# A change to a kernel

A Trainium2 kernel in Tile. Each change is traced through the code before it is run; then its result is given, and at the end why.

## The inputs

From the reference program:

~~~python
kernel_name = 'mk_seq_preln_d1_jaxref_r8_6f34af'
~~~

The reference program's inputs, by name, type and shape:

~~~text
L0_attn_x: float32 [4, 512, 256]
L0_attn_W_in: float32 [256, 256]
L0_attn_b_in: float32 [256]
L0_attn_W_gx: float32 [8, 32, 16]
L0_attn_b_gx: float32 [8, 16]
L0_attn_W_ga: float32 [8, 32, 16]
L0_attn_b_ga: float32 [8, 16]
L0_attn_a_real: float32 [128]
L0_attn_a_imag: float32 [128]
L0_attn_W_out: float32 [256, 256]
L0_attn_b_out: float32 [256]
L0_ffn_gate_w: float32 [32, 256]
L0_ffn_w11: float32 [32, 128, 256]
L0_ffn_w33: float32 [32, 128, 256]
L0_ffn_w22: float32 [32, 256, 128]
L0_ffn_sw1: float32 [256, 256]
L0_ffn_sw2: float32 [256, 256]
L0_ffn_sw3: float32 [256, 256]
~~~

## The kernel

This version passes the check below.

~~~python
import math
from contextlib import ExitStack
import concourse.bass as bass
import concourse.tile as tile
from concourse import mybir
from concourse.masks import make_identity
from concourse._compat import with_exitstack
F32 = mybir.dt.float32
I32 = mybir.dt.int32
AF = mybir.ActivationFunctionType
ALU = mybir.AluOpType
AX = mybir.AxisListType
ET = mybir.EngineType
PSUM = bass.MemoryType.PSUM
DRAM = bass.MemoryType.DRAM
SYNC_DEP = mybir.DependencyInfo(mybir.DependencyClass.Sync, mybir.DependencyReason.DATA)
P = 128
B, T, D = 4, 512, 256
KC = D // P
E, INTER = 32, 128
NSH = 2
G, TOPK_G, TOPK = 8, 4, 6
EPG = E // G
ROUTE_SCALE = 2.5
NT = T // P
EC = 4
CH = 32
NCH = T // CH
LN_EPS = 1e-5
TWO_PI = 2.0 * math.pi
MAGIC = 1.5 * 2.0**23
C_BIN, C_BGX, C_BGA, C_AR, C_AI, C_BOUT, NVEC = 0, 2, 3, 4, 5, 6, 8
BPG = 4
NG = B // BPG
CAP = BPG * T
ROWS = E * CAP
NTILE = (TOPK * CAP - E) // P + E
NTILE += NTILE % 2
W_COL, D_COL, ROW = D, D + E, D + 2 * E
NPART = TOPK + 1
FAR = 1048576.0
@with_exitstack
def kernel_body(ctx, tc, x, w_in, w_gx, w_ga, vecs, w_out, gate, w11, w33, w22, sw1, sw3, sw2, out):
    nc = tc.nc
    V, A, PE, GP, SP = nc.vector, nc.scalar, nc.tensor, nc.gpsimd, nc.sync
    const = ctx.enter_context(tc.tile_pool(name="const", bufs=1))
    wts = ctx.enter_context(tc.tile_pool(name="wts", bufs=1))
    dram = ctx.enter_context(tc.tile_pool(name="dram", bufs=1, space=DRAM))
    stage = ctx.enter_context(ExitStack())
    tmp = stage.enter_context(tc.tile_pool(name="tmp", bufs=1))
    small = stage.enter_context(tc.tile_pool(name="small", bufs=1))
    ps_a = stage.enter_context(tc.tile_pool(name="ps_a", bufs=4, space=PSUM))
    ps_x = stage.enter_context(tc.tile_pool(name="ps_x", bufs=2, space=PSUM))
    ps_s = stage.enter_context(tc.tile_pool(name="ps_s", bufs=2, space=PSUM))
    def load_x(b):
        t = tmp.tile([P, KC, T], F32, tag="x", name=f"x_{b}", bufs=3)
        SP.dma_start(out=t, in_=x[:, b])
        return t
    xs = {0: load_x(0)}
    vec = const.tile([P, NVEC], F32, name="vec")
    SP.dma_start(out=vec, in_=vecs)
    bout = const.tile([1, D], F32, name="bout")
    SP.dma_start(out=bout.rearrange("o (c p) -> o c p", p=P), in_=vecs[:, C_BOUT:].rearrange("(o p) c -> o c p", o=1),
                 allow_slow_non_contiguous=True)
    win_sb = const.tile([P, KC, D], F32, name="win_sb")
    SP.dma_start(out=win_sb, in_=w_in.rearrange("(k p) m -> p k m", p=P))
    nh, hi, hj = w_gx.shape
    hpk = nh // KC
    gws = []
    for name, w in (("wgx_sb", w_gx), ("wga_sb", w_ga)):
        t = const.tile([P, KC, hpk * hj], F32, name=name)
        GP.memset(t, 0.0)
        wv = w.rearrange("(k h) i j -> h i k j", k=KC)
        for h in range(hpk):
            SP.dma_start(out=t[h * hi : (h + 1) * hi, :, h * hj : (h + 1) * hj], in_=wv[h])
        gws.append(t)
    wgx_sb, wga_sb = gws
    xs[1] = load_x(1)
    wout_sb = const.tile([P, KC, D], F32, name="wout_sb")
    SP.dma_start(out=wout_sb, in_=w_out.rearrange("(k p) m -> p k m", p=P))
    gate_sb = const.tile([P, KC, E], F32, name="gate_sb")
    SP.dma_start(out=gate_sb, in_=gate)
    s1 = wts.tile([P, NSH, KC, INTER], F32, name="s1")
    s3 = wts.tile([P, NSH, KC, INTER], F32, name="s3")
    s2 = wts.tile([P, NSH, D], F32, name="s2")
    for t, s in ((s1, sw1), (s3, sw3), (s2, sw2)):
        SP.dma_start(out=t, in_=s)
    ident = const.tile([P, P], F32, name="ident")
    make_identity(nc, ident)
    ones = const.tile([P, P], F32, name="ones")
    V.memset(ones, 1.0)
    def column(name, value):
        t = const.tile([P, 1], F32, name=name)
        V.memset(t, value)
        return t
    eps, magic, halfpi, one = column("eps", LN_EPS), column("magic", MAGIC), column("halfpi", math.pi / 2), column("one", 1.0)
    keep = const.tile([P, T], F32, name="keep")
    V.memset(keep, 1.0)
    V.memset(keep.rearrange("p (c s) -> p c s", s=CH)[:, :, 0:1], 0.0)
    minus = const.tile([P, P], F32, name="minus")
    V.memset(minus, -1.0)
    before = const.tile([P, P], F32, name="before")
    GP.affine_select(out=before, in_=minus, pattern=[[1, P]], compare_op=ALU.is_gt, fill=0.0, base=0, channel_multiplier=-1)
    part = const.tile([P, 1], F32, name="part")
    GP.iota(part, pattern=[[0, 1]], base=0, channel_multiplier=1, allow_small_or_imprecise_dtypes=True)
    enum = const.tile([P, E], F32, name="enum")
    GP.iota(enum, pattern=[[1, E]], base=0, channel_multiplier=0, allow_small_or_imprecise_dtypes=True)
    left = const.tile([1, NT, E], F32, name="left")
    GP.iota(left, pattern=[[0, NT], [-CAP, E]], base=ROWS, channel_multiplier=0, allow_small_or_imprecise_dtypes=True)
    grp = const.tile([P, NT, G + 8 - TOPK_G], F32, name="grp")
    V.memset(grp, -1.0)
    cand = const.tile([P, NT, E + 8 - TOPK], F32, name="cand")
    V.memset(cand, -100.0)
    xg = dram.tile([ROWS, ROW], F32, name="xg")
    zz = dram.tile([NPART * CAP, D], F32, name="zz")
    blank = const.tile([P, ROW], F32, name="blank")
    V.memset(blank, 0.0)
    V.memset(blank[:, D_COL:], FAR)
    fill = SP.dma_start(out=xg.rearrange("(e c) d -> c e d", c=CAP)[:P], in_=blank.unsqueeze(1).to_broadcast([P, E, ROW]))
    puts = []
    sums = []
    def unordered(inst, earlier, key):
        if earlier:
            tc.declare_no_dep(inst.ins, group=key, reason="rows are distinct")
        tc.add_to_no_dep_group(key, inst.ins)
        earlier.append(inst)
    def after(inst, others):
        for o in others:
            tc.add_manual_dep(inst.ins, o.ins.name, SYNC_DEP, reason="rows of a table")
    w13 = wts.tile([P, E, KC, 2, INTER], F32, name="w13")
    w2 = wts.tile([P, E, D], F32, name="w2")
    for c in range(E // EC):
        cut = slice(c * EC, (c + 1) * EC)
        for e in range(c * EC, (c + 1) * EC):
            SP.dma_start(out=w13[:, e, :, 0], in_=w11[:, e])
            SP.dma_start(out=w13[:, e, :, 1], in_=w33[:, e])
        SP.dma_start(out=w2[:, cut], in_=w22[:, cut])
    aim = const.tile([P, 1], F32, name="aim")
    V.tensor_scalar(aim, vec[:, C_AI : C_AI + 1], 1.0 / TWO_PI, None, ALU.mult)
    ar = vec[:, C_AR : C_AR + 1]
    sp_u = const.tile([P, 1], F32, name="sp_u")
    V.scalar_tensor_tensor(sp_u, ar, -1.0, ar, ALU.mult, ALU.max)
    A.activation(sp_u, sp_u, AF.Exp, scale=-1.0)
    sp_s = const.tile([P, 1], F32, name="sp_s")
    V.tensor_scalar(sp_s, sp_u, 2.0, None, ALU.add)
    V.reciprocal(sp_s, sp_s)
    V.tensor_mul(sp_s, sp_s, sp_u)
    sp_q = const.tile([P, 1], F32, name="sp_q")
    V.tensor_mul(sp_q, sp_s, sp_s)
    sp_p = const.tile([P, 1], F32, name="sp_p")
    V.memset(sp_p, 1.0 / 17.0)
    for n in (15, 13, 11, 9, 7, 5, 3, 1):
        V.tensor_scalar(sp_p, sp_p, sp_q, 1.0 / n, ALU.mult, ALU.add)
    V.tensor_mul(sp_p, sp_p, sp_s)
    sp_m = const.tile([P, 1], F32, name="sp_m")
    V.tensor_scalar(sp_m, ar, 0.0, None, ALU.max)
    V.scalar_tensor_tensor(sp_m, sp_p, 2.0, sp_m, ALU.mult, ALU.add)
    hlog = const.tile([P, 1], F32, name="hlog")
    V.tensor_scalar(hlog, sp_m, -4.0, None, ALU.mult)
    glog = const.tile([P, 1], F32, name="glog")
    V.tensor_scalar(glog, sp_m, -8.0, None, ALU.mult)
    wneg_sb = const.tile([P, D], F32, name="wneg_sb")
    V.tensor_scalar(wneg_sb, wout_sb[:, 0], -1.0, None, ALU.mult)
    tokens = const.tile([P, B, NT], F32, name="tokens")
    GP.iota(tokens, pattern=[[T, B], [P - TOPK * CAP, NT]], base=-CAP, channel_multiplier=1,
            allow_small_or_imprecise_dtypes=True)
    def layernorm(dst, src, b, which):
        st = small.tile([P, NT, 6], F32, tag=f"st{which}", name=f"st{which}_{b}")
        mv = small.tile([P, NT, 2], F32, tag=f"mv{which}", name=f"mv{which}_{b}")
        rstd = small.tile([P, NT], F32, tag=f"rstd{which}", name=f"rstd{which}_{b}")
        off = small.tile([P, NT], F32, tag=f"off{which}", name=f"off{which}_{b}")
        for j in range(NT):
            V.bn_stats(st[:, j], src[j])
            V.bn_aggr(mv[:, j], st[:, j])
        A.activation(rstd, mv[:, :, 1], AF.Sqrt, bias=eps)
        V.reciprocal(rstd, rstd)
        V.scalar_tensor_tensor(off, mv[:, :, 0], -1.0, rstd, ALU.mult, ALU.mult)
        for j in range(NT):
            A.activation(dst[j], src[j], AF.Identity, scale=rstd[:, j : j + 1], bias=off[:, j : j + 1])
    def to_features(dst, src, b, which):
        for k in range(KC):
            pt = ps_a.tile([P, T], F32, tag="a", name=f"pt{which}_{b}_{k}")
            for j in range(NT):
                PE.transpose(pt[:, j * P : (j + 1) * P], src[j][:, k * P : (k + 1) * P], ident)
            A.copy(dst[:, k], pt)
    def gates(b):
        xb = xs[b]
        src = []
        for q in range(NT // 2):
            pt = ps_a.tile([P, 2, D], F32, tag="a", name=f"px_{b}_{q}")
            for i in range(2):
                j = 2 * q + i
                for k in range(KC):
                    PE.transpose(pt[:, i, k * P : (k + 1) * P], xb[:, k, j * P : (j + 1) * P], ident)
                src.append(pt[:, i])
        xnt = tmp.tile([P, NT, D], F32, tag="xnt", name=f"xnt_{b}")
        layernorm([xnt[:, j] for j in range(NT)], src, b, 1)
        xn = tmp.tile([P, KC, T], F32, tag="xn", name=f"xn_{b}")
        to_features(xn, [xnt[:, j] for j in range(NT)], b, 1)
        xh = tmp.tile([P, KC + 1, T], F32, tag="xh", name=f"xh_{b}", bufs=2)
        for m in range(KC):
            ph = ps_a.tile([P, T], F32, tag="a", name=f"ph_{b}_{m}")
            for k in range(KC):
                PE.matmul(ph, win_sb[:, k, m * P : (m + 1) * P], xn[:, k], start=(k == 0), stop=(k == KC - 1))
            A.activation(xh[:, 1 + m], ph, AF.Identity, bias=vec[:, C_BIN + m : C_BIN + m + 1])
        gx = tmp.tile([P, T], F32, tag="gx", name=f"gx_{b}", bufs=2)
        ga = tmp.tile([P, T], F32, tag="ga", name=f"ga_{b}", bufs=2)
        for g, w, col in ((ga, wga_sb, C_BGA), (gx, wgx_sb, C_BGX)):
            pg = ps_a.tile([P, T], F32, tag="a", name=f"pg_{b}_{col}")
            half = w.shape[2]
            for k in range(KC):
                PE.matmul(pg[k * half : (k + 1) * half], w[:, k], xh[:, 1 + k], start=True, stop=True)
            A.activation(g, pg, AF.Sigmoid, bias=vec[:, col : col + 1])
        A.activation(xh[:, 0], xh[:, 2], AF.Copy, scale=-1.0)
        return xh, gx, ga
    def core(b, xh, gx, ga):
        def t512(tag):
            return tmp.tile([P, T], F32, tag=tag, name=f"{tag}_{b}")
        def two(v):
            return v.unsqueeze(1).to_broadcast([P, 2, T])
        def sincos(s, c, turns, sign):
            A.activation(c, turns, AF.Abs)
            A.activation(c, c, AF.Sin, scale=-TWO_PI, bias=halfpi)
            A.activation(s, turns, AF.Sin, scale=sign * TWO_PI)
        th, kk, s, c = t512("th"), t512("kk"), t512("s"), t512("c")
        A.activation(th, ga, AF.Copy, scale=aim)
        A.activation(kk, th, AF.Identity, bias=magic)
        V.scalar_tensor_tensor(th, kk, MAGIC, th, ALU.subtract, ALU.subtract)
        ph = t512("ph")
        V.tensor_tensor_scan(ph, keep, th, 0.0, ALU.mult, ALU.add)
        phc = ph.rearrange("p (c s) -> p c s", s=CH)
        ck = small.tile([P, NCH], F32, tag="ck", name=f"ck_{b}")
        cs = small.tile([P, NCH], F32, tag="cs", name=f"cs_{b}")
        co = small.tile([P, NCH + 1], F32, tag="co", name=f"co_{b}")
        V.tensor_copy(cs, phc[:, :, CH - 1])
        V.tensor_scalar(ck, cs, MAGIC, MAGIC, ALU.add, ALU.subtract)
        V.tensor_sub(cs, cs, ck)
        V.memset(co[:, 0:1], 0.0)
        V.tensor_tensor_scan(co[:, 1:], keep[:, 1 : NCH + 1], cs, 0.0, ALU.mult, ALU.add)
        V.tensor_tensor(phc, phc, co[:, :NCH].unsqueeze(2).to_broadcast([P, NCH, CH]), ALU.add)
        A.activation(kk, ph, AF.Identity, bias=magic)
        V.scalar_tensor_tensor(ph, kk, MAGIC, ph, ALU.subtract, ALU.subtract)
        sincos(s, c, th, -1.0)
        sphi, cphi = t512("sphi"), t512("cphi")
        sincos(sphi, cphi, ph, 1.0)
        u, p = kk, th
        A.activation(u, ga, AF.Tanh, scale=hlog)
        A.activation(p, ga, AF.Exp, scale=glog)
        V.scalar_tensor_tensor(u, p, 1.0, u, ALU.add, ALU.mult)
        mag = ga
        A.activation(mag, u, AF.Identity, bias=one)
        V.scalar_tensor_tensor(u, u, 2.0, u, ALU.add, ALU.mult)
        nsq = p
        A.activation(nsq, u, AF.Square)
        r = ph
        V.scalar_tensor_tensor(r, u, 1.0, s, ALU.add, ALU.mult)
        V.scalar_tensor_tensor(s, r, 4.0, s, ALU.mult, ALU.mult)
        V.tensor_mul(r, r, c)
        V.scalar_tensor_tensor(nsq, nsq, 1e-30, s, ALU.max, ALU.add)
        A.activation(nsq, nsq, AF.Sqrt)
        V.scalar_tensor_tensor(s, s, 0.5, u, ALU.mult, ALU.subtract)
        V.tensor_add(s, s, nsq)
        w = tmp.tile([P, 3, T], F32, tag="w", name=f"w_{b}")
        A.activation(w[:, 0], s, AF.Sqrt, scale=0.5)
        A.activation(c, s, AF.Abs_reciprocal_sqrt, scale=0.5)
        V.tensor_mul(r, r, c)
        V.tensor_mul(c, w[:, 0], c)
        V.scalar_tensor_tensor(w[:, 1], c, 2.0, r, ALU.subtract, ALU.mult)
        V.tensor_mul(w[:, :2], w[:, :2], two(gx))
        A.activation(w[:, 2], w[:, 0], AF.Copy, scale=-1.0)
        v = tmp.tile([P, 2, T], F32, tag="v", name=f"v_{b}")
        y = tmp.tile([P, 2, T], F32, tag="y", name=f"y_{b}")
        V.tensor_mul(v, w[:, :2], two(cphi))
        V.tensor_mul(w[:, 1:], w[:, 1:], two(sphi))
        V.tensor_add(v, v, w[:, 1:])
        V.tensor_mul(y, xh[:, 1:], two(v[:, 0]))
        V.tensor_mul(v, xh[:, :2], two(v[:, 1]))
        V.tensor_add(y, y, v)
        g = tmp.tile([P, 2, T], F32, tag="v", name=f"g_{b}")
        for i in range(2):
            V.tensor_tensor_scan(g[:, i], mag, y[:, i], 0.0, ALU.mult, ALU.add)
        hc = tmp.tile([P, 3, T], F32, tag="w", name=f"hc_{b}")[:, :2]
        hs = tmp.tile([P, 2, T], F32, tag="y", name=f"hs_{b}")
        V.tensor_mul(hc, g, two(cphi))
        V.tensor_mul(hs, g, two(sphi))
        return hc, hs
    count = const.tile([P, E], F32, name="count")
    V.memset(count, 0.0)
    def route(b, xn2, row):
        def sm(tag, *shape, dt=F32):
            return small.tile([P, *shape], dt, tag=tag, name=f"{tag}_{b}")
        pl = ps_a.tile([P, NT, E], F32, tag="a", name=f"pl_{b}")
        for t in range(NT):
            for k in range(KC):
                PE.matmul(pl[:, t], xn2[:, k, t * P : (t + 1) * P], gate_sb[:, k], start=(k == 0), stop=(k == KC - 1))
        sc = sm("sc", NT, E)
        A.activation(sc, pl, AF.Sigmoid)
        V.tensor_reduce(grp[:, :, :G], sc.rearrange("p t (g e) -> p t g e", e=EPG), AX.X, ALU.max)
        top = sm("top", NT, 8)
        for t in range(NT):
            V.max(out=top[:, t], in_=grp[:, t])
        V.memset(top[:, :, TOPK_G:], -1.0)
        grep = sm("grep", NT, G + 8 - TOPK_G)
        for t in range(NT):
            V.match_replace(out=grep[:, t], in_to_replace=top[:, t], in_values=grp[:, t], imm_value=2.0)
        gout = sm("gout", NT, G)
        V.tensor_scalar(gout, grep[:, :, :G], 2.0, -4.0, ALU.is_lt, ALU.mult)
        for t in range(NT):
            V.tensor_tensor(cand[:, t, :E].rearrange("p (g e) -> p g e", e=EPG), sc[:, t].rearrange("p (g e) -> p g e", e=EPG),
                            gout[:, t].unsqueeze(2).to_broadcast([P, G, EPG]), ALU.add)
        top2 = sm("top2", NT, 8)
        for t in range(NT):
            V.max(out=top2[:, t], in_=cand[:, t])
        den = sm("den", NT)
        V.tensor_reduce(den, top2[:, :, :TOPK], AX.X, ALU.add)
        V.memset(top2[:, :, TOPK:], -100.0)
        crep = sm("crep", NT, E + 8 - TOPK)
        for t in range(NT):
            V.match_replace(out=crep[:, t], in_to_replace=top2[:, t], in_values=cand[:, t], imm_value=-2.0)
        sel = sm("sel", NT, E)
        V.tensor_scalar(sel, crep[:, :, :E], -2.0, None, ALU.is_equal)
        pr = ps_a.tile([P, NT, E], F32, tag="a", name=f"pr_{b}")
        PE.matmul(pr, ones[:1], left, start=True, stop=False)
        PE.matmul(pr, minus, count.unsqueeze(1).to_broadcast([P, NT, E]), start=False, stop=False)
        for t in range(NT - 1):
            PE.matmul(pr[:, t + 1 :], minus, sel[:, t : t + 1].to_broadcast([P, NT - 1 - t, E]), start=False, stop=False)
        PE.matmul(pr, before, sel, start=False, stop=True)
        v = sm("v", NT, E)
        V.tensor_tensor(v, pr, sel, ALU.mult)
        tv = sm("tv", NT, 8)
        for t in range(NT):
            V.max(out=tv[:, t], in_=v[:, t])
        pos = small.tile([P, NT, 8], I32, tag="pos", name=f"pos_{b}", bufs=2)
        V.tensor_scalar(pos, tv, -1.0, float(ROWS), ALU.mult, ALU.add)
        w = sm("w", NT, E)
        V.reciprocal(den, den)
        V.scalar_tensor_tensor(w, crep[:, :, :E], -2.0, sc, ALU.is_equal, ALU.mult)
        V.tensor_tensor(row[:, :, W_COL:D_COL], w, den.unsqueeze(2).to_broadcast([P, NT, E]), ALU.mult)
        ki = sm("ki", NT, E)
        V.tensor_tensor_scan(ki.rearrange("p t e -> p (t e)"), ones, sel.rearrange("p t e -> p (t e)"), 0.0, ALU.mult, ALU.add)
        V.scalar_tensor_tensor(row[:, :, D_COL:], ki, float(CAP), tokens[:, b].unsqueeze(2).to_broadcast([P, NT, E]),
                               ALU.mult, ALU.add)
        for t in range(NT):
            for k in range(TOPK):
                i = GP.indirect_dma_start(
                    out=xg[:, :], out_offset=bass.IndirectOffsetOnAxis(ap=pos[:, t, k : k + 1], axis=0),
                    in_=row[:, t], in_offset=None, bounds_check=ROWS - 1, oob_is_err=False)
                unordered(i, puts, "puts")
                after(i, [fill])
        more = sm("more", E)
        V.tensor_reduce(more, sel.rearrange("p t e -> p e t"), AX.X, ALU.add)
        V.tensor_tensor(count, count, more, ALU.add)
    def rest(b, hc, hs):
        xb = xs.pop(b)
        x1 = [ps_x.tile([P, 2, D], F32, tag="x1", name=f"x1_{b}_{q}") for q in range(NT // 2)]
        outs = [x1[j // 2][:, j % 2] for j in range(NT)]
        for j in range(NT):
            cut = slice(j * P, (j + 1) * P)
            for k in range(KC):
                PE.matmul(outs[j][:, k * P : (k + 1) * P], xb[:, k, cut], ident, start=(j % 2 == 0 and k == 0), stop=False)
            PE.matmul(outs[j], ones[:1], bout, start=False, stop=False)
        for j in range(NT):
            cut = slice(j * P, (j + 1) * P)
            PE.matmul(outs[j], hc[:, 0, cut], wout_sb[:, 0], start=False, stop=False)
            PE.matmul(outs[j], hc[:, 1, cut], wout_sb[:, 1], start=False, stop=False)
            PE.matmul(outs[j], hs[:, 0, cut], wout_sb[:, 1], start=False, stop=False)
            PE.matmul(outs[j], hs[:, 1, cut], wneg_sb, start=False, stop=(j % 2 == 1))
        row = tmp.tile([P, NT, ROW], F32, tag="row", name=f"row_{b}", bufs=2)
        layernorm([row[:, j, :D] for j in range(NT)], outs, b, 2)
        o = tmp.tile([P, NT, D], F32, tag="xnt", name=f"xs_{b}")
        for q in range(NT // 2):
            A.copy(o[:, 2 * q : 2 * q + 2], x1[q])
        xn2 = tmp.tile([P, KC, T], F32, tag="xn2", name=f"xn2_{b}")
        to_features(xn2, [row[:, j, :D] for j in range(NT)], b, 2)
        route(b, xn2, row)
        a = tmp.tile([P, NSH, T], F32, tag="xn", name=f"sa_{b}")
        for i in range(NSH):
            pg = ps_s.tile([P, T], F32, tag="gu", name=f"sg_{b}_{i}")
            pu = ps_s.tile([P, T], F32, tag="gu", name=f"su_{b}_{i}")
            for dst, w in ((pg, s1), (pu, s3)):
                for k in range(KC):
                    PE.matmul(dst, w[:, i, k], xn2[:, k], start=(k == 0), stop=(k == KC - 1))
            A.activation(a[:, i], pg, AF.Silu)
            V.tensor_tensor(a[:, i], pu, a[:, i], ALU.mult)
        for q in range(NT // 2):
            py = ps_x.tile([P, 2, D], F32, tag="x1", name=f"sy_{b}_{q}")
            PE.matmul(py, ident, o[:, 2 * q : 2 * q + 2], start=True, stop=False)
            for i in range(2):
                j = 2 * q + i
                for k in range(NSH):
                    PE.matmul(py[:, i], a[:, k, j * P : (j + 1) * P], s2[:, k], start=False, stop=(i == 1 and k == NSH - 1))
            A.copy(o[:, 2 * q : 2 * q + 2], py)
        at = TOPK * CAP + b * T
        SP.dma_start(out=zz[at : at + T].rearrange("(j p) d -> p j d", p=P), in_=o)
    def tables():
        def sm(tag, *shape, dt=F32):
            return const.tile([P, *shape], dt, name=tag)
        pc = ps_a.tile([P, E], F32, tag="a", name="pc")
        PE.matmul(pc, ones, count, start=True, stop=True)
        n, nt, cum, base = sm("tn", E), sm("tnt", E), sm("tcum", E), sm("tbase", E)
        V.tensor_copy(n, pc)
        V.tensor_scalar(nt, n, 1.0 / P, (P - 1) / (2.0 * P), ALU.mult, ALU.add)
        V.tensor_scalar(nt, nt, MAGIC, MAGIC, ALU.add, ALU.subtract)
        V.tensor_tensor_scan(cum, ones[:, :E], nt, 0.0, ALU.mult, ALU.add)
        V.tensor_sub(base, cum, nt)
        le, ec = sm("tle", E), sm("tec", 1)
        V.tensor_scalar(le, cum, part, 0.0, ALU.is_le, ALU.add, accum_out=ec)
        V.tensor_scalar(ec, ec, float(E - 1), None, ALU.min)
        oh, jk, bt, nn = sm("toh", E), sm("tjk", E), sm("tbt", 1), sm("tnn", 1)
        V.scalar_tensor_tensor(jk, enum, ec, base, ALU.is_equal, ALU.mult, accum_out=bt)
        V.scalar_tensor_tensor(oh, enum, ec, n, ALU.is_equal, ALU.mult, accum_out=nn)
        off, lim, col = sm("toff", 1), sm("tlim", 1), sm("tcol", 3)
        V.tensor_sub(off, part, bt)
        V.tensor_scalar(off, off, float(P), None, ALU.mult)
        V.tensor_scalar(lim, nn, float(-P), 0.0, ALU.add, ALU.max)
        V.tensor_tensor(lim, lim, off, ALU.min)
        V.tensor_copy(col[:, 0:1], ec)
        V.tensor_scalar(col[:, 1:2], ec, float(CAP), lim, ALU.mult, ALU.add)
        V.tensor_sub(col[:, 2:3], off, lim)
        pt = ps_a.tile([P, P], F32, tag="a", name="ptt")
        PE.transpose(pt[:3], col, ident)
        reg = const.tile([3, P], I32, name="treg")
        V.tensor_copy(reg, pt[:3])
        dg = small.tile([P, 2, P], F32, tag="tdg", name="tdg")
        V.tensor_scalar(dg[:, 0], ident, col[:, 0:1], None, ALU.mult)
        V.tensor_scalar(dg[:, 1], ident, col[:, 2:3], None, ALU.mult)
        pb = ps_a.tile([P, 2, P], F32, tag="a", name="pb")
        PE.matmul(pb, ones, dg, start=True, stop=True)
        et, had = sm("tet", P), sm("thad", P)
        V.tensor_copy(et, pb[:, 0])
        V.tensor_scalar(had, pb[:, 1], part, FAR, ALU.is_gt, ALU.mult)
        return reg, et, had
    made = {0: gates(0), 1: gates(1)}
    for b in range(B):
        h = core(b, *made.pop(b))
        if b + 2 < B:
            xs[b + 2] = load_x(b + 2)
            made[b + 2] = gates(b + 2)
        rest(b, *h)
    reg, et, had = tables()
    stage.close()
    ffn = ctx.enter_context(tc.tile_pool(name="ffn", bufs=2))
    ps_m = ctx.enter_context(tc.tile_pool(name="ps_m", bufs=1, space=PSUM))
    own = ffn.tile([P, B, NT, D], F32, name="own", bufs=1)
    for b in range(B):
        at = TOPK * CAP + b * T
        SP.dma_start(out=own[:, b], in_=zz[at : at + T].rearrange("(j p) d -> p j d", p=P))
    NR = 8
    ORDER = mybir.DependencyInfo(mybir.DependencyClass.NoSync, mybir.DependencyReason.SCHED_ONLY)
    regs, used = {}, {0: [], 1: []}
    def number(t, which, engine, most):
        c, i = divmod(t, NR)
        if (c, which) not in regs:
            loads, regs[c, which] = nc.values_load_multi_w_load_instructions(
                reg[which : which + 1, c * NR : (c + 1) * NR], engines=[engine], min_val=0, max_val=most,
                skip_runtime_bounds_check_because="both are clamped where they are computed")
            for i0 in loads if used[which] else ():
                tc.add_manual_dep(i0.ins, used[which][max(0, len(used[which]) - 3)], ORDER, reason="few registers")
        return regs[c, which][i]
    st = {}
    def read(p):
        rows = ffn.tile([P, 2, ROW], F32, tag="rows", name=f"rows_{p}", bufs=5)
        for i in range(2):
            d = SP.dma_start(out=rows[:, i], in_=xg[bass.ds(number(2 * p + i, 1, ET.SP, ROWS - P), P), :])
            after(d, puts)
            used[1].append(d.ins.name)
        st[p] = [rows]
    def spread(p):
        rows = st[p][0]
        pt = ps_m.tile([P, 2, KC, P], F32, tag="xt", name=f"pxt_{p}")
        for i in range(2):
            for k in range(KC):
                PE.transpose(pt[:, i, k], rows[:, i, k * P : (k + 1) * P], ident)
        xt = ffn.tile([P, 2, KC, P], F32, tag="xt", name=f"xt_{p}")
        A.copy(xt, pt)
        oh = ffn.tile([P, 2, E], F32, tag="oh", name=f"oh_{p}")
        ee = et[:, 2 * p : 2 * p + 2].unsqueeze(2).to_broadcast([P, 2, E])
        V.tensor_tensor(oh, enum.unsqueeze(1).to_broadcast([P, 2, E]), ee, ALU.is_equal)
        pick = ffn.tile([P, 2, 2, E], F32, tag="pick", name=f"pick_{p}")
        V.tensor_tensor(pick, rows[:, :, D:].rearrange("p i (w e) -> p i w e", e=E),
                        oh.unsqueeze(2).to_broadcast([P, 2, 2, E]), ALU.mult)
        cd = ffn.tile([P, 2, 2], F32, tag="cd", name=f"cd_{p}", bufs=4)
        V.tensor_reduce(cd, pick, AX.X, ALU.add)
        place = ffn.tile([P, 2], I32, tag="place", name=f"place_{p}", bufs=12)
        V.tensor_tensor(place, cd[:, :, 1], had[:, 2 * p : 2 * p + 2], ALU.add)
        st[p] = [xt, cd, place]
    def up(p):
        xt, cd, place = st[p]
        gu = ps_m.tile([P, 2, 2, INTER], F32, tag="gu", name=f"gu_{p}", bufs=2)
        for i in range(2):
            e = number(2 * p + i, 0, ET.PE, E - 1)
            for k in range(KC):
                m = PE.matmul(gu[:, i], xt[:, i, k], w13[:, bass.ds(e, 1), k].rearrange("p o w i -> p (o w i)"),
                              start=(k == 0), stop=(k == KC - 1))
            used[0].append(m.ins.name)
        s = ffn.tile([P, 2, INTER], F32, tag="silu", name=f"silu_{p}")
        A.activation(s, gu[:, :, 0], AF.Silu)
        a = ffn.tile([P, 2, INTER], F32, tag="act", name=f"act_{p}")
        for i in range(2):
            V.scalar_tensor_tensor(a[:, i], s[:, i], cd[:, i, 0:1], gu[:, i, 1], ALU.mult, ALU.mult)
        st[p] = [a, place]
    def down(p):
        a, place = st.pop(p)
        pt = ps_m.tile([P, 2, P], F32, tag="at", name=f"pat_{p}")
        for i in range(2):
            PE.transpose(pt[:, i], a[:, i], ident)
        at = ffn.tile([P, 2, P], F32, tag="at", name=f"at_{p}")
        V.tensor_copy(at, pt)
        py = ps_m.tile([P, 2, D], F32, tag="y", name=f"y_{p}", bufs=2)
        for i in range(2):
            e = number(2 * p + i, 0, ET.PE, E - 1)
            PE.matmul(py[:, i], at[:, i], w2[:, bass.ds(e, 1)].rearrange("p o d -> p (o d)"), start=True, stop=True)
        y = ffn.tile([P, 2, D], F32, tag="ysb", name=f"ysb_{p}", bufs=6)
        A.activation(y, py, AF.Copy, scale=ROUTE_SCALE)
        for i in range(2):
            s = GP.indirect_dma_start(
                out=zz[: TOPK * CAP], out_offset=bass.IndirectOffsetOnAxis(ap=place[:, i : i + 1], axis=0),
                in_=y[:, i], in_offset=None, bounds_check=TOPK * CAP - 1, oob_is_err=False)
            unordered(s, sums, "sums")
    n = NTILE // 2
    AHEAD = 4
    for p in range(AHEAD):
        read(p)
    for p in range(n + 2):
        if p + AHEAD < n:
            read(p + AHEAD)
        if p < n:
            spread(p)
        if 0 <= p - 1 < n:
            up(p - 1)
        if 0 <= p - 2 < n:
            down(p - 2)
    zk = zz[: TOPK * CAP].rearrange("(k t) d -> t k d", k=TOPK)
    for b in range(B):
        o = ffn.tile([P, KC, T], F32, tag="o", name=f"o_{b}")
        for j in range(NT):
            at = b * T + j * P
            z = ffn.tile([P, TOPK, D], F32, tag="z", name=f"z_{b}_{j}", bufs=4)
            d = (SP if j % 2 == 0 else A).dma_start(out=z, in_=zk[at : at + P])
            after(d, sums)
            half = TOPK // 2
            V.tensor_tensor(z[:, :half], z[:, :half], z[:, half:], ALU.add)
            for k in range(1, half):
                V.tensor_tensor(z[:, 0], z[:, 0], z[:, k], ALU.add)
            pt = ps_m.tile([P, KC, P], F32, tag="z", name=f"pz_{b}_{j}")
            for k in range(KC):
                cut = slice(k * P, (k + 1) * P)
                PE.matmul(pt[:, k], z[:, 0, cut], ident, start=True, stop=False)
                PE.matmul(pt[:, k], own[:, b, j, cut], ident, start=False, stop=True)
            A.copy(o[:, :, j * P : (j + 1) * P], pt)
        SP.dma_start(out=out[:, b], in_=o)
def kernel(**inputs):
    import numpy as np
    import concourse.bacc as bacc
    from concourse.bass_utils import run_bass_kernel_spmd
    def get(name):
        return np.asarray(inputs[name])
    def attn(name):
        return get("L0_attn_" + name)
    def up(w):
        return w.reshape(-1, INTER, KC, P).transpose(3, 0, 2, 1)
    cols = [attn("b_in").reshape(2, P), attn("b_gx").reshape(1, P), attn("b_ga").reshape(1, P),
            attn("a_real").reshape(1, P), attn("a_imag").reshape(1, P), attn("b_out").reshape(2, P)]
    args = {
        "x": attn("x").reshape(B, T, KC, P).transpose(3, 0, 2, 1),
        "w_in": attn("W_in"),
        "w_gx": attn("W_gx"),
        "w_ga": attn("W_ga"),
        "vecs": np.concatenate(cols, 0).T,
        "w_out": attn("W_out"),
        "gate": get("L0_ffn_gate_w").reshape(E, KC, P).transpose(2, 1, 0),
        "w11": up(get("L0_ffn_w11")),
        "w33": up(get("L0_ffn_w33")),
        "w22": get("L0_ffn_w22").transpose(2, 0, 1),
        "sw1": up(get("L0_ffn_sw1")),
        "sw3": up(get("L0_ffn_sw3")),
        "sw2": get("L0_ffn_sw2").reshape(D, NSH, INTER).transpose(2, 1, 0),
    }
    nc = bacc.Bacc("TRN2", target_bir_lowering=False, num_devices=1)
    arrays, aps = {}, []
    for name, a in args.items():
        a = np.ascontiguousarray(a)
        arrays[f"in_{name}_dram"] = a
        aps.append(nc.dram_tensor(f"in_{name}_dram", a.shape, mybir.dt.from_np(a.dtype), kind="ExternalInput").ap())
    aps.append(nc.dram_tensor("out_dram", (P, B, KC, T), F32, kind="ExternalOutput").ap())
    with tile.TileContext(nc) as tc:
        kernel_body(tc, *aps)
    r = run_bass_kernel_spmd(nc, [arrays], core_ids=[0])
    got = r.results[0]["out_dram"]
    return np.ascontiguousarray(got.transpose(1, 3, 2, 0)).reshape(B, T, D)
~~~

## The check

Each version is built for the chip and then run in the instruction-level simulator with its race detector on. The run must end, and the outputs must be finite and agree with the reference within bounds. A version can fail by a data race, a semaphore race, a deadlock, NaN or inf, wrong values, a read of memory that it has not written, or a refusal by the build. The simulator fills memory that was never written with NaN and refuses most reads of bytes that still belong to an earlier tile. Tile gives a tile its slot at its first write; tiles of one tag take their slots in the order in which the code first writes them, while other ready work may be reordered; a deadlock over slots is found when the kernel is built. The race detector takes semaphore waits and drains, with what follows from them, as order. Queue order serves between TensorE's matmuls and transposes, except in the row-tile case below; on another engine it does not order a compute instruction's write after an earlier compute instruction's read, whatever the distance. It also counts as data races, when nothing orders them, two engines on one PSUM bank and 32-partition quadrant, reads included; two matmuls from different row tiles of one tiling mode into one bank and quadrant; and two Pool instructions in which different Q7 cores both read or both write the same 16 partitions, the cores being counted from each operand's start partition. A wait on an engine's compute instruction covers its earlier compute instructions. Most reads of SBUF or PSUM bytes last written under another tensor's name are refused, padding included.

## Change 1, to the kernel above

~~~diff
--- before.py
+++ after.py
@@ -37,7 +37,8 @@
 NTILE = (TOPK * CAP - E) // P + E
 NTILE += NTILE % 2
 W_COL, D_COL, ROW = D, D + E, D + 2 * E
-NPART = TOPK + 1
+NSUM = TOPK // 2
+SPARE = 4 * P
 FAR = 1048576.0
 @with_exitstack
 def kernel_body(ctx, tc, x, w_in, w_gx, w_ga, vecs, w_out, gate, w11, w33, w22, sw1, sw3, sw2, out):
@@ -112,13 +113,19 @@
     cand = const.tile([P, NT, E + 8 - TOPK], F32, name="cand")
     V.memset(cand, -100.0)
     xg = dram.tile([ROWS, ROW], F32, name="xg")
-    zz = dram.tile([NPART * CAP, D], F32, name="zz")
+    zz = dram.tile([NSUM * CAP + SPARE, D], F32, name="zz")
     blank = const.tile([P, ROW], F32, name="blank")
     V.memset(blank, 0.0)
     V.memset(blank[:, D_COL:], FAR)
     fill = SP.dma_start(out=xg.rearrange("(e c) d -> c e d", c=CAP)[:P], in_=blank.unsqueeze(1).to_broadcast([P, E, ROW]))
     puts = []
     sums = []
+    zeros = const.tile([P, D], F32, name="zeros")
+    V.memset(zeros, 0.0)
+    zv = zz[: NSUM * CAP].rearrange("(t k) d -> t k d", k=NSUM)
+    clear = [SP.dma_start(out=v.rearrange("(c p) d -> p c d", p=P),
+                          in_=zeros.unsqueeze(1).to_broadcast([P, v.shape[0] // P, D]))
+             for v in (*(zv[:, k] for k in range(1, NSUM)), zz[NSUM * CAP :])]
     def unordered(inst, earlier, key):
         if earlier:
             tc.declare_no_dep(inst.ins, group=key, reason="rows are distinct")
@@ -162,7 +169,12 @@
     wneg_sb = const.tile([P, D], F32, name="wneg_sb")
     V.tensor_scalar(wneg_sb, wout_sb[:, 0], -1.0, None, ALU.mult)
     tokens = const.tile([P, B, NT], F32, name="tokens")
-    GP.iota(tokens, pattern=[[T, B], [P - TOPK * CAP, NT]], base=-CAP, channel_multiplier=1,
+    GP.iota(tokens, pattern=[[NSUM * T, B], [NSUM * P - TOPK, NT]], base=-1, channel_multiplier=NSUM,
+            allow_small_or_imprecise_dtypes=True)
+    fourth = const.tile([P, NT], F32, name="fourth")
+    GP.iota(fourth, pattern=[[TOPK, NT]], base=NSUM + 1, channel_multiplier=0, allow_small_or_imprecise_dtypes=True)
+    spare = const.tile([P, NTILE], F32, name="spare")
+    GP.iota(spare, pattern=[[0, NTILE * P // SPARE], [P, SPARE // P]], base=NSUM * CAP, channel_multiplier=1,
             allow_small_or_imprecise_dtypes=True)
     def layernorm(dst, src, b, which):
         st = small.tile([P, NT, 6], F32, tag=f"st{which}", name=f"st{which}_{b}")
@@ -336,10 +348,11 @@
         V.reciprocal(den, den)
         V.scalar_tensor_tensor(w, crep[:, :, :E], -2.0, sc, ALU.is_equal, ALU.mult)
         V.tensor_tensor(row[:, :, W_COL:D_COL], w, den.unsqueeze(2).to_broadcast([P, NT, E]), ALU.mult)
-        ki = sm("ki", NT, E)
+        ki, late = sm("ki", NT, E), sm("late", NT, E)
         V.tensor_tensor_scan(ki.rearrange("p t e -> p (t e)"), ones, sel.rearrange("p t e -> p (t e)"), 0.0, ALU.mult, ALU.add)
-        V.scalar_tensor_tensor(row[:, :, D_COL:], ki, float(CAP), tokens[:, b].unsqueeze(2).to_broadcast([P, NT, E]),
-                               ALU.mult, ALU.add)
+        V.tensor_tensor(late, ki, fourth.unsqueeze(2).to_broadcast([P, NT, E]), ALU.is_ge)
+        V.tensor_tensor(ki, ki, tokens[:, b].unsqueeze(2).to_broadcast([P, NT, E]), ALU.add)
+        V.scalar_tensor_tensor(row[:, :, D_COL:], late, -float(NSUM), ki, ALU.mult, ALU.add)
         for t in range(NT):
             for k in range(TOPK):
                 i = GP.indirect_dma_start(
@@ -390,8 +403,7 @@
                 for k in range(NSH):
                     PE.matmul(py[:, i], a[:, k, j * P : (j + 1) * P], s2[:, k], start=False, stop=(i == 1 and k == NSH - 1))
             A.copy(o[:, 2 * q : 2 * q + 2], py)
-        at = TOPK * CAP + b * T
-        SP.dma_start(out=zz[at : at + T].rearrange("(j p) d -> p j d", p=P), in_=o)
+        clear.append(SP.dma_start(out=zv[b * T : (b + 1) * T, 0].rearrange("(j p) d -> p j d", p=P), in_=o))
     def tables():
         def sm(tag, *shape, dt=F32):
             return const.tile([P, *shape], dt, name=tag)
@@ -428,7 +440,7 @@
         PE.matmul(pb, ones, dg, start=True, stop=True)
         et, had = sm("tet", P), sm("thad", P)
         V.tensor_copy(et, pb[:, 0])
-        V.tensor_scalar(had, pb[:, 1], part, FAR, ALU.is_gt, ALU.mult)
+        V.scalar_tensor_tensor(had, pb[:, 1], part, spare, ALU.is_gt, ALU.mult)
         return reg, et, had
     made = {0: gates(0), 1: gates(1)}
     for b in range(B):
@@ -441,10 +453,6 @@
     stage.close()
     ffn = ctx.enter_context(tc.tile_pool(name="ffn", bufs=2))
     ps_m = ctx.enter_context(tc.tile_pool(name="ps_m", bufs=1, space=PSUM))
-    own = ffn.tile([P, B, NT, D], F32, name="own", bufs=1)
-    for b in range(B):
-        at = TOPK * CAP + b * T
-        SP.dma_start(out=own[:, b], in_=zz[at : at + T].rearrange("(j p) d -> p j d", p=P))
     NR = 8
     ORDER = mybir.DependencyInfo(mybir.DependencyClass.NoSync, mybir.DependencyReason.SCHED_ONLY)
     regs, used = {}, {0: [], 1: []}
@@ -482,7 +490,9 @@
         cd = ffn.tile([P, 2, 2], F32, tag="cd", name=f"cd_{p}", bufs=4)
         V.tensor_reduce(cd, pick, AX.X, ALU.add)
         place = ffn.tile([P, 2], I32, tag="place", name=f"place_{p}", bufs=12)
-        V.tensor_tensor(place, cd[:, :, 1], had[:, 2 * p : 2 * p + 2], ALU.add)
+        to = ffn.tile([P, 2], F32, tag="to", name=f"to_{p}")
+        V.tensor_tensor(to, cd[:, :, 1], spare[:, 2 * p : 2 * p + 2], ALU.min)
+        V.tensor_tensor(place, to, had[:, 2 * p : 2 * p + 2], ALU.max)
         st[p] = [xt, cd, place]
     def up(p):
         xt, cd, place = st[p]
@@ -514,8 +524,9 @@
         A.activation(y, py, AF.Copy, scale=ROUTE_SCALE)
         for i in range(2):
             s = GP.indirect_dma_start(
-                out=zz[: TOPK * CAP], out_offset=bass.IndirectOffsetOnAxis(ap=place[:, i : i + 1], axis=0),
-                in_=y[:, i], in_offset=None, bounds_check=TOPK * CAP - 1, oob_is_err=False)
+                out=zz[:, :], out_offset=bass.IndirectOffsetOnAxis(ap=place[:, i : i + 1], axis=0),
+                in_=y[:, i], in_offset=None, bounds_check=NSUM * CAP + SPARE - 1, compute_op=ALU.add)
+            after(s, clear if len(sums) < NSUM else [sums[-NSUM]])
             unordered(s, sums, "sums")
     n = NTILE // 2
     AHEAD = 4
@@ -530,23 +541,17 @@
             up(p - 1)
         if 0 <= p - 2 < n:
             down(p - 2)
-    zk = zz[: TOPK * CAP].rearrange("(k t) d -> t k d", k=TOPK)
     for b in range(B):
         o = ffn.tile([P, KC, T], F32, tag="o", name=f"o_{b}")
         for j in range(NT):
             at = b * T + j * P
-            z = ffn.tile([P, TOPK, D], F32, tag="z", name=f"z_{b}_{j}", bufs=4)
-            d = (SP if j % 2 == 0 else A).dma_start(out=z, in_=zk[at : at + P])
+            z = ffn.tile([P, NSUM, D], F32, tag="z", name=f"z_{b}_{j}", bufs=8)
+            d = (SP if j % 2 == 0 else A).dma_start(out=z, in_=zv[at : at + P])
             after(d, sums)
-            half = TOPK // 2
-            V.tensor_tensor(z[:, :half], z[:, :half], z[:, half:], ALU.add)
-            for k in range(1, half):
-                V.tensor_tensor(z[:, 0], z[:, 0], z[:, k], ALU.add)
             pt = ps_m.tile([P, KC, P], F32, tag="z", name=f"pz_{b}_{j}")
             for k in range(KC):
-                cut = slice(k * P, (k + 1) * P)
-                PE.matmul(pt[:, k], z[:, 0, cut], ident, start=True, stop=False)
-                PE.matmul(pt[:, k], own[:, b, j, cut], ident, start=False, stop=True)
+                for i in range(NSUM):
+                    PE.matmul(pt[:, k], z[:, i, k * P : (k + 1) * P], ident, start=(i == 0), stop=(i == NSUM - 1))
             A.copy(o[:, :, j * P : (j + 1) * P], pt)
         SP.dma_start(out=out[:, b], in_=o)
 def kernel(**inputs):
~~~

### Trace

1. Hunks in order.
- `NPART` goes; `NSUM` = 3 and `SPARE` = 512 arrive.
- `zz` shrinks to [6144 + 512, 256] in DRAM. `zeros` [P, 256] joins `const`. `clear` holds DMAs that zero parts k = 1, 2 and the spare rows.
- `tokens` has new numbers; `fourth` [P, 4] and `spare` [P, 128] join `const`.
- `route`: new tag `late` [P, 4, 32] in `small`; the destination column is computed anew.
- `rest` writes the shared expert result to `zv[..., 0]` and appends that DMA to `clear`.
- `tables`: `had` now multiplies by `spare`.
- `own` and its loads go. `spread` gains tag `to`.
- `down` scatters with `compute_op=ALU.add` and waits by `sums[-NSUM]`.
- The tail reads three parts into `z` (bufs 8) and sums them on TensorE.

2. Are the iota shapes right? CAP = 4·512 = 2048 and ROWS = 65536. NTILE = (12288 − 32)//128 + 32 = 95 + 32 = 127, made 128. The `spare` pattern is [[0, 32], [128, 4]], which is 128 values, equal to NTILE. Value at tile t, partition p: 6144 + 128·(t mod 4) + p, at most 6655, the last row of `zz`. Shapes close.

3. Does a choice reach its row? `ki` is a scan over (t, e), so in block t it is 6t + r with r = 1..6. `tokens` = 1536b + 378t − 1 + 3p. The sum is 3(512b + 128t + p) + r − 1. `fourth` = 6t + 4, so `late` is 1 for r ≥ 4 and three is subtracted. `late` reads `ki` before the in-place add. For b=0, t=0, p=0: r=1 gives row 0, r=3 row 2, r=4 row 0, r=6 row 2. For b=3, t=3, p=127, r=6: 3·2047 + 2 = 6143, the last sum row. All integers are below 2^24, so they are exact in fp32.

4. Do blank and repeated rows land in the spare region? A blank row has FAR, and `ALU.min` with `spare` gives the spare row. A repeated row has `pb[:, 1] > part`, so `had` = `spare`, and `ALU.max` picks it over a valid `to` below 6144. Otherwise `had` = 0 and `to` stays. The tiles after the last used one have off − lim ≥ 128, so all their rows go to spare. No index passes the bound 6655, and within one scatter every index is distinct: one expert holds a token once, and spare rows differ by p. The indirect scatter's unique-index rule of the Trainium skill's DMA page is kept.

5. Can two accumulates in flight meet on a row? The same DMA page warns that an accumulate reads its destination and writes later with nothing holding the bytes. Ranks r and r+3 of one token share a row. Between their experts lie two experts that also hold that token, so each has at least one tile; the two scatters are at least three apart. Scatter i waits on `sums[-3]`, which is i−3. Scatter i−4 was waited for by i−1, which stands before i on the Pool queue. Spare rows repeat every four tiles, and the same chain covers them. Scatters 0, 1, 2 wait on all of `clear`: two part clears, the spare clear and four shared writes. Neighbours i−1 and i−2 touch different parts or different tokens. No collision shows in the order as written.

6. Who writes what the tail reads? Part 0 of each token comes from `rest`, parts 1 and 2 from `clear`, then the adds. `after(d, sums)` names every scatter. The matmul chain for column block k opens with start and closes with stop before block k+1 starts in the same bank, so clearing bits for k+1 loses no sum of k.

7. Engine legality. `had` takes one PSUM input, `pb[:, 1]`, a `[P, 1]` scalar, and `spare` in SBUF. The accumulating DMA is issued from GpSimd, which the DMA page requires. `to` is fp32 and `place` int32; `min` and `max` are ordinary VectorE operations.

8. Is there room in SBUF? Before `stage.close()` the pools `const`, `wts`, `tmp` and `small` are live together. Bytes per partition:
- `wts`: `w13` 65536, `w2` 32768, `s1`, `s3`, `s2` 2048 each: 104448.
- `tmp`: `x` 12288, `xnt` 4096, `xn` 4096, `xh` 12288, `gx`+`ga` 8192, seven `t512` tags 14336, `w` 6144, `v` 4096, `y` 4096, `row` 2·5120 = 10240, `xn2` 4096: 83968.

9. `const`, unpadded. `vec` 32, `bout` 1024, `win_sb` 2048, the two gate weights 1024 (half = 64, since two halves fill 128 partitions of `pg`), `wout_sb` 2048, `gate_sb` 256: 6432. `ident`, `ones` 1024, four columns 16, `keep` 2048, `minus`, `before` 1024, `part` 4, `enum` 128, `left` 512, `grp` 192, `cand` 544, `blank` 1280: 13204. Eight columns 32, `wneg_sb` 1024, `tokens` 64, `count` 128: 14452. `tables`: seven [P, 32] tiles 896, small ones 32, `treg` 512, `tet` and `thad` 1024: 16916. The change adds `zeros` 1024, `fourth` 16, `spare` 512: 18468.

10. `small`, unpadded. Layernorm tags 320; `ck`, `cs`, `co` 196. `sc` 512, `top` 128, `grep` 192, `gout` 128, `top2` 128, `den` 16, `crep` 544, `sel` 512, `v` 512, `tv` 128, `pos` 2·128 = 256, `w` 512, `ki` 512, `more` 128, `tdg` 1024: 5232. The change adds `late` 512. Total 6260.

11. Sum after: 104448 + 83968 + 18468 + 6260 = 213144. The Trainium skill's SBUF page gives 224 KiB less 16 KiB scratch, about 208 KiB = 212992. The total is 152 bytes over, with no padding counted. With each slot rounded up to 32 bytes, `const` becomes 19008 and `small` 6368, total 213792, or 800 over. Before the change the figures were 211080 and 211712, both inside the limit, which agrees with a passing build. The freed `own` (16384 bytes) lies in `ffn`, opened after `stage.close()`, so it gives nothing back to the first stage.

12. Weighing. The routing numbers, clears and three-apart ordering hold on paper. The space sum passes the limit by a small margin under either rounding, and allocation is met before any instruction runs. The doubt is in the word "about" on the limit and in how tags are counted. The forecast is that the build runs out of SBUF while the first-stage pools are laid out; if it fits, the accumulating scatter ordered by `after(s, clear if len(sums) < NSUM else [sums[-NSUM]])` is the riskiest access.

Verdict before the run: the build refuses it (chance of passing: 30 in 100).

### Result

The version was refused by the build.

~~~text
ValueError: Not enough space for pool "small" with 6.21875 kb per partition, max_allocated=0 in MemoryType.SB. There was 5.28125 kb per partition left
  Pool allocated at kernel.py:52
  line 592, in kernel: kernel_body(tc, *aps)
~~~

## Trying a fix

Step 11 found this shortage. Its padded 6368 bytes for `small` are the message's 6.21875 kb; 5.28125 kb is 5408, so 960 bytes are missing. `blank[:, :D]` already holds zeros, so dropping `zeros` frees 1024 in `const` and keeps every clear.

~~~diff
--- before.py
+++ after.py
@@ -121,9 +121,7 @@
     puts = []
     sums = []
-    zeros = const.tile([P, D], F32, name="zeros")
-    V.memset(zeros, 0.0)
     zv = zz[: NSUM * CAP].rearrange("(t k) d -> t k d", k=NSUM)
     clear = [SP.dma_start(out=v.rearrange("(c p) d -> p c d", p=P),
-                          in_=zeros.unsqueeze(1).to_broadcast([P, v.shape[0] // P, D]))
+                          in_=blank[:, :D].unsqueeze(1).to_broadcast([P, v.shape[0] // P, D]))
              for v in (*(zv[:, k] for k in range(1, NSUM)), zz[NSUM * CAP :])]
     def unordered(inst, earlier, key):
~~~

`small` should now find 6432 bytes for its 6368, a margin of 64. `FAR` in `blank` starts at column 288, beyond the 256 columns read, so the clears still write zeros. The second stage loses `own` and gains only the small `to`, so it should fit. The remaining risk is the accumulating scatters: whether `sums[-NSUM]` keeps its wait inside the no-dependency group, and whether every shared row stays three scatters apart. Chance of passing: 66 in 100.

The patched version failed with a data race.

~~~text
RaceCondition: Single-core race (core 0)
READ(zz_143) without proper synchronization with prior op WRITE(zz_143) that updates DMASW2_49 to 208, but this READ only waited on DMASW2_49 >= 192. Both are SDMA packets (numbered per (queue, engine) ring, over the whole run, in the order their producers registered them): prior is packet #98 on SWDGE queue 0 (qPoolDynamic) engine 0; current is packet #102 on SWDGE queue 0 (qPoolDynamic) engine 0: same ring (engine 0), but no packet from #98 up to (not including) #102 carries DMB, and a bit on the later packet itself orders nothing before it. Remedy: DMB on the earlier packet (or one between  [cut]
[cut]
~~~

### A second try, on top of the first

The first fault is gone; one that it hid now shows. The message, cut at its remedy, gives an SDMA read of `zz` on qPoolDynamic that waited for `DMASW2_49` >= 192 while the earlier write raises it to 208. Packets #98 and #102 are likely scatters 2 and 6, whose repeated or blank rows share `spare` rows, since those recur every four tiles. Scatter 6 names only scatter 3; step 5 took the order after 2 from scatter 5. `after` adds that edge before `unordered` declares no dependency inside `sums`, which likely drops it. With `compute_op=ALU.add` "rows are distinct" no longer holds. A repair must supply completion order: leave the group and wait for the previous scatter, which assumes no issue order.

~~~diff
--- before.py
+++ after.py
@@ -525,6 +525,6 @@
                 out=zz[:, :], out_offset=bass.IndirectOffsetOnAxis(ap=place[:, i : i + 1], axis=0),
                 in_=y[:, i], in_offset=None, bounds_check=NSUM * CAP + SPARE - 1, compute_op=ALU.add)
-            after(s, clear if len(sums) < NSUM else [sums[-NSUM]])
-            unordered(s, sums, "sums")
+            after(s, sums[-1:] or clear)
+            sums.append(s)
     n = NTILE // 2
     AHEAD = 4
~~~

Each scatter now waits for the full count of the one before, and the first waits for every clear and shared write, so any two accumulates on one row are ordered through the chain. Nothing declares these edges away any more. The price is lost overlap between neighbouring scatters. `y` and `place` slots are released later, yet in chain order, so a deadlock is unlikely. What remains is a fault elsewhere in the tail that this race hid. Chance of passing: 84 in 100.

The patched version passed the check.

The pass confirms that chained completions close the race. The chain adds more order than needed: it orders neighbouring scatters that share no row and gives up the three in flight that `sums[-NSUM]` meant to keep. The run does not separate leaving the group from the tighter wait, so the dropped edge stays likely. The check reports no other fault. The patched version was not run on a chip.

## Why change 1 failed

A pool must fit in what the pools open with it leave; the message states that rule. Before the change a margin of 1120 bytes protected `small`.

The second fault has its rule on the DMA page of the Trainium skill: an accumulate must wait for the completion of an earlier DMA that writes the same bytes, on the same ring too. Here that wait must also survive the no-dependency group. Before the change, repeated and blank rows fell out of bounds and the plain scatters wrote distinct rows.

On a chip. The build refuses this version, so no program exists and nothing reaches a chip.

The trace in hindsight. The forecast was right. Steps 8 to 11 decided it; the padded 6368 for `small` matches the message to the byte. Step 11's "800 over" is against 212992; the message gives 960. Adding the 5408 left to the padded `const`, `wts` and `tmp` (207424) gives 212832, 160 less, whose owner is not printed. The result settles the doubt over "about" and tag counting.

Step 4 is false in "The tiles after the last used one have off − lim ≥ 128": if expert 31 has no token, `nt` is 0, and the first such tile has `off` = 0, `lim` = 0. Its rows are then the blank fill, so `FAR` still sends them to spare.

Step 5 is false in its claim for spare rows, "the same chain covers them": the first patched run showed an accumulate not ordered after an earlier write. The step counted the waits but left out the `unordered` call that follows each of them. If the packets are scatters 2 and 6, one half of "Scatter i−4 was waited for by i−1, which stands before i on the Pool queue" failed in that run. Step 12's "three-apart ordering hold on paper" falls with it. Step 12 had named this access as the riskiest if the version fitted. The patched version passes with a stricter chain.

To carry over. When a change adds constants or tags to SBUF pools near the limit, add up, padded to 32 bytes, the pools open at the same time; memory freed in a pool opened after they close does not count. When scatters come to write rows in common, accumulating or not, check again every declaration that their rows are distinct.
